# A change to a kernel

A Trainium2 kernel in raw Bass. Each change is traced through the code before it is run; then its result is given, and at the end why.

## The inputs

From the reference program:

~~~python
kernel_name = 'mk_gnn_resnorm_d4_gnn_r32_d251a2'
~~~

The reference program's inputs, by name, type and shape:

~~~text
x: float32 [3125, 128]
src: int32 [103125]
dst: int32 [103125]
edge_attr_13: float32 [103125, 13]
edge_type_64: int32 [103125]
edge_weight1: float32 [103125, 1]
L0_gnn_W: float32 [128, 128]
L0_gnn_att_src: float32 [4, 32]
L0_gnn_att_dst: float32 [4, 32]
L0_gnn_W_edge: float32 [13, 128]
L0_gnn_att_edge: float32 [4, 32]
L0_gnn_bias: float32 [128]
L0_gnn_ln_gamma: float32 [128]
L0_gnn_ln_beta: float32 [128]
L1_gnn_weight: float32 [8, 128, 128]
L1_gnn_w_comp: float32 [64, 8]
L1_gnn_h_bias: float32 [128]
L1_gnn_loop_weight: float32 [128, 128]
L2_gnn_Wq1: float32 [128, 128]
L2_gnn_bq1: float32 [128]
L2_gnn_Wk1: float32 [128, 128]
L2_gnn_bk1: float32 [128]
L2_gnn_Wv1: float32 [128, 128]
L2_gnn_bv1: float32 [128]
L2_gnn_Ws1: float32 [128, 128]
L2_gnn_bs1: float32 [128]
L2_gnn_Wq2: float32 [128, 128]
L2_gnn_bq2: float32 [128]
L2_gnn_Wk2: float32 [128, 128]
L2_gnn_bk2: float32 [128]
L2_gnn_Wv2: float32 [128, 128]
L2_gnn_bv2: float32 [128]
L2_gnn_Ws2: float32 [128, 128]
L2_gnn_bs2: float32 [128]
L3_gnn_W1: float32 [128, 128]
L3_gnn_b1: float32 [128]
L3_gnn_W2: float32 [128, 128]
L3_gnn_b2: float32 [128]
~~~

## The kernel

This version passes the check below. Parts that the changes do not touch are left out, as marked.

~~~python
from contextlib import ExitStack
import concourse.bass as bass
from concourse import mybir
ALU = mybir.AluOpType
ACT = mybir.ActivationFunctionType
AX = mybir.AxisListType
F32 = mybir.dt.float32
I32 = mybir.dt.int32
F16 = mybir.dt.float16
N = 3125
E = 103125
D = 128
BN = 121
NB = 26
NP = NB * BN
# ... lines 16 to 24 left out
PAIRS = (BN + 1) // 2
CB = 9
BANKS = -(-PAIRS // CB)
HI = 4
HBANKS = -(-NB // HI)
NT = -(-E // 128)
# ... lines 31 to 33 left out
WIN = 32
ROUND = 1.5 * 2 ** 23
def phase_semaphores(nc, ctx, name):
# ... lines 37 to 41 left out
    def sem(n):
        own.append(nc.alloc_semaphore(name=name + n))
        return own[-1]
# ... lines 45 to 63 left out
def build(nc, a, out):
    with ExitStack() as top:
        def keep(name, shape, dt=F32):
            return top.enter_context(nc.sbuf_tensor(name, shape, dt))
        X = keep("X", [BN, NB, D])
        RES = keep("RES", [BN, NB, 152])
        Q = keep("Q", [BN, NB, D])
        SKIP = keep("SKIP", [BN, NB, D])
        eye = keep("eye", [128, 128])
# ... lines 73 to 83 left out
        counts = nc.dram_tensor("counts", [NB, BN, NP], F32).ap()
# ... lines 85 to 110 left out
        with ExitStack() as ctx:
            g["dense"] = (ctx.enter_context(nc.sbuf_tensor("kT", [D, NP], F32)),
                          ctx.enter_context(nc.sbuf_tensor("qT", [D, NP], F32)),
                          ctx.enter_context(nc.sbuf_tensor("VAL", [BN, NB, D + 1], F32)))
# ... lines 115 to 121 left out
def plan_steps(nc, a, X, eye, iota, pidx, base_t, off_t, neg_t, keep_t, steps_i):
    PF = E // 128 + 1
    with ExitStack() as ctx:
        sb = lambda n, s, dt=F32: ctx.enter_context(nc.sbuf_tensor(n, s, dt))
        sem = phase_semaphores(nc, ctx, "plan")
# ... lines 127 to 129 left out
        ones = sb("ones", [128, 128])
# ... lines 131 to 140 left out
        ps = ctx.enter_context(nc.psum_tensor("ps_plan", [128, 512], F32))
        ps2 = ctx.enter_context(nc.psum_tensor("ps_plan2", [128, 512], F32))
        loaded, counted, summed, ready, spread = (sem(n) for n in ("loaded", "counted", "summed", "ready", "spread"))
# ... lines 144 to 226 left out
def project(g, name, weights, table, kind, scale=1.0, source=None):
    nc, a, X, RES, Q, SKIP, eye, cnt1 = (g[k] for k in ("nc", "a", "X", "RES", "Q", "SKIP", "eye", "cnt1"))
# ... lines 229 to 231 left out
    with ExitStack() as ctx:
        sb = lambda n, s, dt=F32: ctx.enter_context(nc.sbuf_tensor(name + n, s, dt))
        sem = phase_semaphores(nc, ctx, name)
# ... lines 235 to 248 left out
        psT = ctx.enter_context(nc.psum_tensor(name + "psT", [128, 2, 512], F32))
# ... lines 250 to 339 left out
        for sem, each in done:
            sp.wait_ge(sem, s * each)
        issue(s)
def attention_pass(g, name, table, width, H, gat):
    nc, a, RES, Q = (g[k] for k in ("nc", "a", "RES", "Q"))
    C = D // H
# ... lines 346 to 349 left out
    NC = D + 2 * H + 1 + extra
    QW = 4 if gat else D
    with ExitStack() as ctx:
        sb = lambda n, s, dt=F32: ctx.enter_context(nc.sbuf_tensor(name + n, s, dt))
        sem = phase_semaphores(nc, ctx, name)
        G = sb("G", [128, 2, T, GW])
# ... lines 356 to 360 left out
        O = sb("O", [128, T, BN])
# ... lines 362 to 371 left out
        TI = sb("TI", [128, 6, H])
        TS = sb("TS", [H, 6, 128])
        UV = sb("UV", [H, 2, 128])
        LR = sb("LR", [H, 2, 128])
# ... lines 376 to 386 left out
        psQ = ctx.enter_context(nc.psum_tensor(name + "psQ", [128, 3, 512], F32))
        psA = ctx.enter_context(nc.psum_tensor(name + "psA", [128, 512], F32))
        psT = ctx.enter_context(nc.psum_tensor(name + "psT", [128, 2, 512], F32))
        psB = ctx.enter_context(nc.psum_tensor(name + "psB", [128, 512], F32))
# ... lines 391 to 393 left out
        S = {n: sem(n) for n in names}
# ... lines 395 to 415 left out
                    sp.sem_inc(S["waited"], 1)
# ... lines 417 to 419 left out
                    sp.sem_inc(S["waited"], 1)
# ... lines 421 to 435 left out
        def _(pe):
            pe.sem_inc(S["slots_free"], 2 * NG)
            with pe.Fori(0, g["n_pairs"](pe)) as i:
                for u in range(2):
# ... lines 440 to 443 left out
                    if gat:
                        pe.wait_ge(S["spread_free"], s + 1)
                        for t in range(T):
                            mmi = nc.tensor.matmul(psQ[:, u, t * QW:(t + 1) * QW], onehot[:, t, :],
                                                   Q[:, bass.ds(blk, 1), 0:QW].rearrange("p a f -> p (a f)"), start=True, stop=True)
                        mmi.then_inc(S["spread_ready"], 1)
                    for b, tiles in enumerate(BATCH if not gat else ()):
                        pe.wait_ge(S["spread_free"], s * NG + b + 1)
                        for j, t in enumerate(tiles):
                            mmi = nc.tensor.matmul(psQ[:, b % 3, j * QW:(j + 1) * QW], onehot[:, t, :],
# ... lines 454 to 456 left out
                    for k in range(6):
                        mmi = nc.tensor.transpose(psT[0:H, k // 4, (k % 4) * 128:(k % 4 + 1) * 128], TI[:, k, :], g["eye"][:])
# ... lines 459 to 461 left out
                    for k in range(2):
                        mmi = nc.tensor.transpose(psB[:, k * H:(k + 1) * H], LR[:, k, :], g["eye"][0:H, 0:H])
                    mmi.then_inc(S["carry_turned"], 1)
                    pe.wait_ge(S["sums_free"], s + 1)
                    for b, tiles in enumerate(BATCH):
                        pe.wait_ge(S["values_ready"], s * NG + b + 1)
                        for t in tiles:
                            mmi = nc.tensor.matmul(psA[0:BN, 0:NC], O[:, t, :], G[:, u, t, vo:vo + NC],
# ... lines 470 to 631 left out
def count_neighbours(g):
    nc, a, deg, eye, iota, counts, more_i, steps_i = (
# ... lines 634 to 637 left out
    with ExitStack() as ctx:
        sb = lambda n, s, dt=F32: ctx.enter_context(nc.sbuf_tensor("cn" + n, s, dt))
        sem = phase_semaphores(nc, ctx, "cn")
        tri = sb("tri", [BN, BN])
        ones = sb("ones", [BN, BN])
        cum = sb("cum", [1, 3, NB])
        top = sb("top", [BN, 1])
# ... lines 645 to 655 left out
        L = sb("L", [128, 2, PAIRS, BN], F16)
        K = sb("K", [128, 2, PAIRS, 2 * NB], F16)
        CO = sb("CO", [BN, 2, NB, BN])
        ps = ctx.enter_context(nc.psum_tensor("cnps", [128, BANKS, 512], F32))
        psT = ctx.enter_context(nc.psum_tensor("cnpsT", [128, 512], F32))
        S = {n: sem(n) for n in ("ready", "totalled", "summed", "started", "paired", "starts_known", "tabled", "turned", "turned_out",
                                 "places_ready", "blocks_ready", "counted", "copied", "waited")}
# ... lines 663 to 698 left out
            V.tensor_tensor(cum[:, 2, :], cum[:, 1, :], cum[:, 0, :], ALU.subtract).then_inc(S["summed"], 1)
# ... lines 700 to 747 left out
        def _(pe):
# ... lines 749 to 755 left out
            for h in range(2):
# ... lines 757 to 759 left out
                mmi = nc.tensor.matmul(psT[0:n, h * 64 + NB:h * 64 + 2 * NB], pick, deg[:], start=True, stop=True)
            mmi.then_inc(S["paired"], 1)
            for k, blocks in enumerate(groups):
# ... lines 763 to 765 left out
                for i, b in enumerate(blocks):
                    for h, x in enumerate((lo, hi)):
                        mmi = nc.tensor.transpose(psT[:, (2 * i + h) * PAIRS:(2 * i + h + 1) * PAIRS],
                                                  x[:, b].rearrange("p a j -> p (a j)"), eye[0:PAIRS, 0:PAIRS])
                mmi.then_inc(S["turned"], 1)
            with pe.Fori(0, NB // 2) as i:
                for u in range(2):
                    for c, pairs in enumerate(chunks):
# ... lines 774 to 777 left out
                        for j, p in enumerate(pairs):
                            mmi = nc.tensor.matmul(ps[0:BN, c, j * 2 * NB:(j + 1) * 2 * NB], L[:, u, p, :], K[:, u, p, :],
# ... lines 780 to 802 left out
                    sp.sem_inc(S["waited"], 1)
# ... lines 804 to 807 left out
def count_neighbours_any(g):
    nc, a, counts, iota = (g[k] for k in ("nc", "a", "counts", "iota"))
    banks = [list(range(h, min(h + HI, NB))) for h in range(0, NB, HI)]
    with ExitStack() as ctx:
        sb = lambda n, s, dt=F32: ctx.enter_context(nc.sbuf_tensor("ca" + n, s, dt))
        sem = phase_semaphores(nc, ctx, "ca")
# ... lines 814 to 820 left out
        L = sb("L", [128, BN], F16)
        K = sb("K", [128, NP], F16)
        acc = sb("acc", [BN, NP])
        ps = ctx.enter_context(nc.psum_tensor("caps", [128, HBANKS, 512], F32))
        S = {n: sem(n) for n in ("keys_in", "waited", "edges_in", "hot", "counted", "added", "stored")}
# ... lines 826 to 829 left out
        def _(sp):
            sp.dma_start(keys[:], a["keys"].partition_broadcast(128)).then_inc(S["keys_in"], 16)
            sp.sem_inc(S["added"], 1)
            n = steps(sp)
            with sp.If(n > 0), sp.Fori(0, n) as s:
# ... lines 835 to 837 left out
                sp.sem_inc(S["waited"], 1)
                sp.dma_start(src[:], a["src_p"][bass.ds(e, CH)].rearrange("(p t) -> p t", p=128)).then_inc(S["edges_in"], 16)
                sp.dma_start(dst[:], a["dst_p"][bass.ds(e + 1, CH)].rearrange("(p t) -> p t", p=128)).then_inc(S["edges_in"], 16)
                sp.wait_ge(S["added"], s + 2)
                sp.sem_inc(S["waited"], 1)
                sp.dma_start(counts[bass.ds(blk, 1)].rearrange("a l n -> (a l) n"), acc[:]).then_inc(S["stored"], 16)
                sp.wait_ge(S["stored"], s * 16 + 16)
                sp.sem_inc(S["edges_in"], 1)
        @block.vector
        def _(dve):
# ... lines 848 to 853 left out
            with dve.If(n > 0), dve.Fori(0, n) as s:
# ... lines 855 to 881 left out
                for k, his in enumerate(banks):
                    c = slice(his[0] * BN, (his[-1] + 1) * BN)
                    V.scalar_tensor_tensor(out=acc[:, c], in0=acc[:, c], scalar=g["keep_t"][0:BN, sc],
                                           in1=ps[0:BN, k, 0:len(his) * BN], op0=ALU.mult, op1=ALU.add)
# ... lines 886 to 888 left out
        def _(pe):
            n = steps(pe)
            with pe.If(n > 0), pe.Fori(0, n) as s:
                for t in range(T):
                    pe.wait_ge(S["hot"], s * T + t + 1)
                    for k, his in enumerate(banks):
                        mmi = nc.tensor.matmul(ps[0:BN, k, 0:len(his) * BN], L[:], K[:, his[0] * BN:(his[-1] + 1) * BN],
                                               start=(t == 0), stop=(t == T - 1))
                    mmi.then_inc(S["counted"], 1)
def dense_sum(g, name):
    nc, RES, SKIP, counts = (g[k] for k in ("nc", "RES", "SKIP", "counts"))
    with ExitStack() as ctx:
        sem = phase_semaphores(nc, ctx, name)
        C = ctx.enter_context(nc.sbuf_tensor(name + "C", [BN, 2, NB, BN], F32))
        ps = ctx.enter_context(nc.psum_tensor(name + "ps", [128, 2, 512], F32))
        S = {n: sem(n) for n in ("waited", "summed", "taken")}
        counts_in = [sem(f"counts_in{u}") for u in range(2)]
        block = ctx.enter_context(nc.Block())
        @block.sync
        def _(sp):
            with sp.Fori(0, NB // 2) as i:
                for u in range(2):
                    sp.wait_ge(S["summed"], i * 2 + u + 1)
                    sp.sem_inc(S["waited"], 1)
                    sp.dma_start(C[:, u].rearrange("p h d -> p (h d)"),
                                 counts[bass.ds(i * 2 + u, 1)].rearrange("a l n -> (a l) n")).then_inc(counts_in[u], 16)
        @block.tensor
        def _(pe):
            pe.sem_inc(S["summed"], 2)
            with pe.Fori(0, NB // 2) as i:
                for u in range(2):
                    pe.wait_ge(counts_in[u], i * 16 + 16)
                    pe.wait_ge(S["taken"], i * 2 + u + 1)
                    for h in range(NB):
                        mmi = nc.tensor.matmul(ps[0:BN, u, 0:D], C[:, u, h, :], SKIP[:, h, :], start=(h == 0), stop=(h == NB - 1))
                    mmi.then_inc(S["summed"], 1)
        @block.vector
        def _(dve):
            dve.sem_inc(S["taken"], 2)
            with dve.Fori(0, NB // 2) as i:
                for u in range(2):
                    dve.wait_ge(S["summed"], i * 2 + u + 3)
                    nc.vector.tensor_copy(RES[:, bass.ds(i * 2 + u, 1), 0:D].rearrange("p a f -> p (a f)"),
                                          ps[0:BN, u, 0:D]).then_inc(S["taken"], 1)
            dve.drain()
def tile_tables(g):
    nc, a, eye, wide_i = (g[k] for k in ("nc", "a", "eye", "wide_i"))
    with ExitStack() as ctx:
        sb = lambda n, s, dt=F32: ctx.enter_context(nc.sbuf_tensor("tt" + n, s, dt))
        sem = phase_semaphores(nc, ctx, "tt")
        dst = sb("dst", [128, NT], I32)
        first = sb("first", [128, NT], I32)
        w = sb("w", [128, NT])
        real = sb("real", [128, NT])
        top = sb("top", [128, 1])
        one = sb("one", [1, 1])
        ps = ctx.enter_context(nc.psum_tensor("ttps", [128, 512], F32))
        loaded, reduced, turned = (sem(n) for n in ("loaded", "reduced", "turned"))
        block = ctx.enter_context(nc.Block())
        @block.sync
        def _(sp):
            sp.dma_start(dst[:], a["dst_cols"]).then_inc(loaded, 16)
            sp.dma_start(first[:], a["dst_cols"][0, :].partition_broadcast(128)).then_inc(loaded, 16)
        @block.vector
        def _(dve):
            V = nc.vector
            dve.wait_ge(loaded, 32)
            node_in_window(nc, w, dst, first)
# ... lines 957 to 961 left out
            V.tensor_reduce(top[:], w[:], AX.X, ALU.max).then_inc(reduced, 1)
            dve.wait_ge(turned, 1)
            V.tensor_reduce(one[:], ps[0:1, 0:128], AX.X, ALU.max)
# ... lines 965 to 968 left out
        def _(pe):
            pe.wait_ge(reduced, 1)
            nc.tensor.matmul(ps[0:1, 0:128], top[:], eye[:], start=True, stop=True).then_inc(turned, 1)
def node_in_window(nc, w, dst, first):
    v = lambda x: x[:, 0:NT].rearrange("p (g t) -> p g t", t=GT)
    for tiles in TB:
        t0, n = tiles[0], len(tiles)
        nc.vector.tensor_tensor(v(w)[:, :, t0:t0 + n], v(dst)[:, :, t0:t0 + n],
                                v(first)[:, :, t0:t0 + 1].broadcast_to([128, NT // GT, n]), ALU.subtract)
def relation_tiles(g, name, table):
    nc, a, RES, X, iota, eye = (g[k] for k in ("nc", "a", "RES", "X", "iota", "eye"))
    NBAS = 8
    NGR = NT // GT
    with ExitStack() as ctx:
        sb = lambda n, s, dt=F32: ctx.enter_context(nc.sbuf_tensor(name + n, s, dt))
        sem = phase_semaphores(nc, ctx, name)
        G = sb("G", [128, 2, GT, D])
        idx = sb("idx", [128, 2, GT], I32)
        dst = sb("dst", [128, NT], I32)
        first = sb("first", [128, NT], I32)
# ... lines 989 to 996 left out
        AT = sb("AT", [128, NP + WIN, NBAS])
# ... lines 998 to 1000 left out
        psW = ctx.enter_context(nc.psum_tensor(name + "psW", [128, 2, 512], F32))
        psC = ctx.enter_context(nc.psum_tensor(name + "psC", [128, 512], F32))
        psX = ctx.enter_context(nc.psum_tensor(name + "psX", [128, 2, 512], F32))
        psR = ctx.enter_context(nc.psum_tensor(name + "psR", [128, 2, 512], F32))
        S = {n: sem(n) for n in ("consts", "waited", "types_ready", "coef_made", "coef_used", "products_ready", "summed",
                                 "slots_free", "added", "x_turned", "x_copied", "rows_done", "rows_used")}
        sources_in = [sem(f"sources_in{u}") for u in range(2)]
        types_in = [sem(f"types_in{u}") for u in range(2)]
        gathered = [[sem(f"gathered{u}{b}") for b in range(len(TB))] for u in range(2)]
# ... lines 1010 to 1012 left out
        def _(sp):
            for dst_, src_ in ((dst[:], a["dst_cols"]), (first[:], a["dst_cols"][0, :].partition_broadcast(128)),
                               (wgt[:, 0:NT], a["weight_cols"]), (wc[:], a["L1_gnn_w_comp"]),
                               (bases[:], a["L1_gnn_weight"].rearrange("b i o -> i b o")), (loopw[:], a["L1_gnn_loop_weight"])):
                sp.dma_start(dst_, src_).then_inc(S["consts"], 16)
            sp.dma_start(typ[:, 0, :], a["type_p"][0:GT * 128].partition_broadcast(64)).then_inc(types_in[0], 16)
            with sp.Fori(0, NGR // 2) as i:
                for u in range(2):
                    sp.wait_ge(S["types_ready"], i * 2 + u + 1)
                    sp.wait_ge(S["slots_free"], (i * 2 + u) * NBT + NBT)
                    sp.sem_inc(S["waited"], 1)
                    sp.dma_start(idx[:, u, :], a["src_cols"][:, bass.ds((i * 2 + u) * GT, GT)]).then_inc(sources_in[u], 16)
                    sp.dma_start(typ[:, 1 - u, :], a["type_p"][bass.ds((i * 2 + u + 1) * (GT * 128), GT * 128)].partition_broadcast(64)
                                 ).then_inc(types_in[1 - u], 16)
        @block.gpsimd
        def _(pool):
            with pool.Fori(0, NGR // 2) as i:
                for u in range(2):
                    pool.wait_ge(sources_in[u], i * 16 + 16)
                    for b, tiles in enumerate(TB):
                        pool.wait_ge(S["slots_free"], (i * 2 + u) * NBT + (b + 1))
                        pool.sem_inc(S["waited"], 1)
# ... lines 1035 to 1039 left out
        def _(pe):
            pe.sem_inc(S["slots_free"], 2 * NBT)
            pe.wait_ge(S["consts"], 96)
            onehot = tyo[:].rearrange("r (t p) -> r t p", p=128)
            def coefficients():
                for t in range(GT):
                    mmi = nc.tensor.matmul(psC[:, t * NBAS:(t + 1) * NBAS], onehot[:, t, :], wc[:], start=True, stop=True)
                mmi.then_inc(S["coef_made"], 1)
            pe.wait_ge(S["types_ready"], 2)
            coefficients()
            with pe.Fori(0, NGR // 2) as i:
                for u in range(2):
                    for b, tiles in enumerate(TB):
# ... lines 1053 to 1057 left out
                        for j, t in enumerate(tiles):
                            mmi = nc.tensor.matmul(psW[:, p, 0:WIN * NBAS], G[:, u, t, :],
                                                   CO[:, p, j].rearrange("p w b -> p (w b)"), start=(j == 0), stop=(t == tiles[-1]))
                        mmi.then_inc(S["summed"], 1)
                        pe.wait_ge(S["summed"], k)
                        pe.sem_inc(S["slots_free"], 1)
# ... lines 1064 to 1067 left out
            for b in range(NB + 1):
                if b < NB:
                    if b >= 2:
                        pe.wait_ge(S["x_copied"], b - 1)
                    nc.tensor.transpose(psX[:, b % 2, 0:BN], X[:, b, :], eye[0:BN, 0:BN]).then_inc(S["x_turned"], 1)
# ... lines 1073 to 1090 left out
        def _(dve):
            V = nc.vector
            dve.sem_inc(S["types_ready"], 1)
            dve.wait_ge(S["consts"], 96)
            node_in_window(nc, w, dst, first)
# ... lines 1096 to 1099 left out
            def match_targets(u, gt):
                V.tensor_tensor(OW[:, u], iota[:, 0:WIN].unsqueeze(1).broadcast_to([128, GT, WIN]),
                                w[:, gt].unsqueeze(2).broadcast_to([128, GT, WIN]), ALU.is_equal)
            def weigh(u, gt):
                V.tensor_tensor(coef[:, u], psC[:, 0:GT * NBAS].rearrange("p (t b) -> p t b", b=NBAS),
                                wgt[:, gt].unsqueeze(2).broadcast_to([128, GT, NBAS]), ALU.mult).then_inc(S["coef_used"], 1)
            def products(u, b, p):
                t0, n = TB[b][0], len(TB[b])
                V.tensor_tensor(CO[:, p, 0:n], OW[:, u, t0:t0 + n, :].unsqueeze(3).broadcast_to([128, n, WIN, NBAS]),
                                coef[:, u, t0:t0 + n, :].unsqueeze(2).broadcast_to([128, n, WIN, NBAS]),
# ... lines 1110 to 1119 left out
            dve.sem_inc(S["added"], 2)
            with dve.Fori(0, NGR // 2) as i:
                for u in range(2):
                    later = bass.ds((i * 2 + u + 1) * GT, GT)
# ... lines 1124 to 1126 left out
                    for b, tiles in enumerate(TB):
# ... lines 1128 to 1133 left out
                        base = dve.value_load(first[0:1, bass.ds((i * 2 + u) * GT + tiles[0], 1)], min_val=0, max_val=N - 1)
                        at = AT[:, bass.ds(base, WIN), :].rearrange("p w b -> p (w b)")
                        dve.wait_ge(S["summed"], k + 1)
                        V.tensor_tensor(at, at, psW[:, p, 0:WIN * NBAS], ALU.add).then_inc(S["added"], 1)
# ... lines 1138 to 1141 left out
            for b in range(NB):
                dve.wait_ge(S["rows_done"], b + 1)
                V.tensor_copy(RES[:, b, 0:D], psR[0:BN, b % 2, 0:D]).then_inc(S["rows_used"], 1)
            dve.drain()
def relation_pass(g, name, table):
    nc, a, RES, X = (g[k] for k in ("nc", "a", "RES", "X"))
    NBAS = 8
    HB = NBAS // 2
    with ExitStack() as ctx:
        sb = lambda n, s, dt=F32: ctx.enter_context(nc.sbuf_tensor(name + n, s, dt))
        sem = phase_semaphores(nc, ctx, name)
        G = sb("G", [128, T, D])
# ... lines 1154 to 1161 left out
        O = sb("O", [128, T, BN])
# ... lines 1163 to 1168 left out
        psA = ctx.enter_context(nc.psum_tensor(name + "psA", [128, 2, 512], F32))
        psC = ctx.enter_context(nc.psum_tensor(name + "psC", [128, 512], F32))
        psX = ctx.enter_context(nc.psum_tensor(name + "psX", [128, 512], F32))
        psR = ctx.enter_context(nc.psum_tensor(name + "psR", [128, 512], F32))
        S = {n: sem(n) for n in ("consts", "waited", "edges_in", "edges_used", "slots_free", "types_ready", "coef_made", "products_ready",
                                 "products_used", "sums_done", "sums_free", "block_ready", "block_turned", "block_copied", "rows_done",
                                 "rows_used")}
        gathered = [sem(f"gathered{b}") for b in range(NG)]
        block = ctx.enter_context(nc.Block())
        @block.sync
        def _(sp):
            sp.dma_start(wc[:], a["L1_gnn_w_comp"]).then_inc(S["consts"], 16)
            sp.dma_start(bases[:], a["L1_gnn_weight"].rearrange("b i o -> i b o")).then_inc(S["consts"], 16)
            sp.dma_start(loopw[:], a["L1_gnn_loop_weight"]).then_inc(S["consts"], 16)
# ... lines 1183 to 1186 left out
        def _(pool):
            with pool.If(g["is_wide"](pool) > 0), pool.Fori(0, g["n_steps"](pool)) as s:
                pool.wait_ge(S["edges_in"], s * 64 + 64)
                for b, tiles in enumerate(BATCH):
                    pool.wait_ge(S["slots_free"], s * NG + b + 1)
                    pool.sem_inc(S["waited"], 1)
# ... lines 1193 to 1197 left out
        def _(pe):
            pe.sem_inc(S["slots_free"], NG)
            pe.wait_ge(S["consts"], 48)
            with pe.If(g["is_wide"](pe) > 0), pe.Fori(0, g["n_steps"](pe)) as s:
                pe.wait_ge(S["types_ready"], s + 1)
                onehot = tyo[:].rearrange("r (p t) -> r t p", t=T)
                for t in range(T):
                    mmi = nc.tensor.matmul(psC[:, t * NBAS:(t + 1) * NBAS], onehot[:, t, :], wc[:], start=True, stop=True)
                mmi.then_inc(S["coef_made"], 1)
                pe.wait_ge(S["block_ready"], s + 1)
                nc.tensor.transpose(psX[:, 0:BN], XB[:], g["eye"][0:BN, 0:BN]).then_inc(S["block_turned"], 1)
                pe.wait_ge(S["sums_free"], s + 1)
                for b, tiles in enumerate(BATCH):
                    pe.wait_ge(gathered[b], s * (16 * len(tiles)) + 16 * len(tiles))
                    for t in tiles:
                        pe.wait_ge(S["products_ready"], s * T + t + 1)
                        for k in range(2):
                            mmi = nc.tensor.matmul(psA[:, k, 0:HB * BN], G[:, t, :],
                                                   CO[:, t % 4, k * HB:(k + 1) * HB, :].rearrange("p b d -> p (b d)"),
                                                   start=(t == 0), stop=(t == T - 1))
                        mmi.then_inc(S["products_used"], 1)
                    pe.wait_ge(S["products_used"], s * T + tiles[-1] + 1)
                    pe.sem_inc(S["slots_free"], 1)
                mmi = nc.tensor.matmul(psR[0:1, 0:1], wc[0:1, 0:1], wc[0:1, 0:1], start=True, stop=True)
                mmi.then_inc(S["sums_done"], 1)
# ... lines 1223 to 1228 left out
        def _(dve):
# ... lines 1230 to 1232 left out
            dve.sem_inc(S["sums_free"], 1)
            dve.sem_inc(S["rows_used"], 1)
            with dve.If(g["is_wide"](dve) > 0), dve.Fori(0, g["n_steps"](dve)) as s:
                blk = dve.value_load(g["steps_i"][0:1, bass.ds(s, 1)], min_val=0, max_val=NB - 1)
                sc = bass.ds(s, 1)
                dve.wait_ge(S["edges_in"], s * 64 + 64)
                V.tensor_scalar(tyo[:], typ[:], g["iota_p"][0:64, 0:1], None, ALU.is_equal).then_inc(S["types_ready"], 1)
                V.tensor_copy(XB[:], X[:, bass.ds(blk, 1), :].rearrange("p a f -> p (a f)")).then_inc(S["block_ready"], 1)
                V.tensor_scalar(dstf[:], dst3[:], g["base_t"][:, sc], None, ALU.subtract)
                dve.drain()
                V.tensor_tensor(O[:], g["iota"][:, 0:BN].unsqueeze(1).broadcast_to([128, T, BN]),
                                dstf[:, 1:T + 1].unsqueeze(2).broadcast_to([128, T, BN]), ALU.is_equal)
                dve.wait_ge(S["coef_made"], s + 1)
                V.tensor_tensor(coef[:], psC[:, 0:T * NBAS].rearrange("p (t b) -> p t b", b=NBAS),
                                wgt[:].unsqueeze(2).broadcast_to([128, T, NBAS]), ALU.mult).then_inc(S["edges_used"], 1)
                dve.drain()
                for t in range(T):
                    if t >= 4:
                        dve.wait_ge(S["products_used"], s * T + t - 3)
                    V.tensor_tensor(CO[:, t % 4], O[:, t:t + 1, :].broadcast_to([128, NBAS, BN]),
                                    coef[:, t, :].unsqueeze(2).broadcast_to([128, NBAS, BN]), ALU.mult).then_inc(S["products_ready"], 1)
# ... lines 1254 to 1262 left out
                dve.sem_inc(S["sums_free"], 1)
                dve.sem_inc(S["rows_used"], 1)
                dve.wait_ge(S["rows_done"], s + 1)
                V.tensor_copy(RES[:, bass.ds(blk, 1), 0:D].rearrange("p a f -> p (a f)"), psR[0:BN, 0:D]).then_inc(S["rows_used"], 1)
                dve.drain()
def project_turned(g, name, c, source):
    nc, a, Q, SKIP, eye, dense = (g[k] for k in ("nc", "a", "Q", "SKIP", "eye", "dense"))
    kT, qT, VAL = dense
    with ExitStack() as ctx:
        sb = lambda n, s, dt=F32: ctx.enter_context(nc.sbuf_tensor(name + n, s, dt))
        sem = phase_semaphores(nc, ctx, name)
# ... lines 1274 to 1277 left out
        psX = ctx.enter_context(nc.psum_tensor(name + "psX", [128, 2, 512], F32))
        psY = ctx.enter_context(nc.psum_tensor(name + "psY", [128, 2, 512], F32))
        psZ = ctx.enter_context(nc.psum_tensor(name + "psZ", [128, 2, 512], F32))
        loaded, turned, copied, made, used = (sem(n) for n in ("loaded", "turned", "copied", "made", "used"))
        block = ctx.enter_context(nc.Block())
        @block.sync
        def _(sp):
            for i, n in enumerate("kqvs"):
# ... lines 1286 to 1290 left out
                    sp.dma_start(bias[:, (i - 2) * D:(i - 1) * D], b.partition_broadcast(BN)).then_inc(loaded, 16)
        @block.tensor
        def _(pe):
            pe.wait_ge(loaded, 128)
            for b in range(NB + 1):
                if b < NB:
                    if b >= 2:
                        pe.wait_ge(copied, b - 1)
                    nc.tensor.transpose(psX[:, b % 2, 0:BN], source[:, b, 0:D], eye[0:BN, 0:BN]).then_inc(turned, 1)
                if b >= 1:
                    u = (b - 1) % 2
                    pe.wait_ge(copied, b)
                    if b >= 3:
                        pe.wait_ge(used, b - 2)
                    nc.tensor.matmul(psY[0:BN, u, 0:2 * D], xT[:, u, :], w[:, 2:4, :].rearrange("p a f -> p (a f)"),
                                     start=True, stop=True)
                    for i in range(2):
                        mmi = nc.tensor.matmul(psZ[:, u, i * BN:(i + 1) * BN], w[:, i, :], xT[:, u, :], start=True, stop=True)
                    mmi.then_inc(made, 1)
        @block.scalar
        def _(act):
            for b in range(NB):
                act.wait_ge(turned, b + 1)
                if b >= 2:
                    act.wait_ge(made, b - 1)
                nc.scalar.copy(xT[:, b % 2, :], psX[:, b % 2, 0:BN]).then_inc(copied, 1)
        @block.vector
        def _(dve):
            V = nc.vector
            V.memset(VAL[:, :, D:D + 1], 1.0)
            dve.wait_ge(loaded, 128)
            for b in range(NB):
                u = b % 2
                at = slice(b * BN, (b + 1) * BN)
                dve.wait_ge(made, b + 1)
                V.tensor_tensor(VAL[:, b, 0:D], psY[0:BN, u, 0:D], bias[:, 0:D], ALU.add)
                V.tensor_tensor(SKIP[:, b, :], psY[0:BN, u, D:2 * D], bias[:, D:2 * D], ALU.add)
                V.tensor_scalar(kT[:, at], psZ[:, u, 0:BN], col[:, 0:1], None, ALU.add)
                V.tensor_scalar(qT[:, at], psZ[:, u, BN:2 * BN], col[:, 1:2], float(D) ** -0.5, ALU.add,
                                ALU.mult).then_inc(used, 1)
            dve.drain()
def dense_attention(g, name):
    nc, RES, eye, counts, dense = (g[k] for k in ("nc", "RES", "eye", "counts", "dense"))
    kT, qT, VAL = dense
# ... lines 1335 to 1345 stand in the diff
        ones = sb("ones", [BN, BN])
        big = sb("big", [BN, 1])
# ... lines 1348 to 1457 stand in the diff
    with ExitStack() as ctx:
        sb = lambda n, s, dt=F32: ctx.enter_context(nc.sbuf_tensor(name + n, s, dt))
        sem = phase_semaphores(nc, ctx, name)
        mean = sb("mean", [BN, NB])
        var = sb("var", [BN, NB])
        tmp = sb("tmp", [BN, NB, D])
        row = {n: sb(n, [BN, D]) for n in loads}
        sm = sb("sm", [BN, NB, 32])
        loaded, asked, rooted, stored = (sem(n) for n in ("loaded", "asked", "rooted", "stored"))
        block = ctx.enter_context(nc.Block())
        @block.sync
        def _(sp):
            for n in loads:
                sp.dma_start(row[n][:], a[n].partition_broadcast(BN)).then_inc(loaded, 16)
            if store is not None:
                sp.wait_ge(asked, n_sqrt + 1)
                src, dst = store
                full = N // BN
                sp.dma_start(dst[0:full * BN].rearrange("(b p) f -> p b f", p=BN), src[:, 0:full, :]).then_inc(stored, 16)
                sp.dma_start(dst[full * BN:N], src[0:N - full * BN, full, :]).then_inc(stored, 16)
                sp.wait_ge(stored, 32)
        @block.scalar
        def _(act):
            k = 0
            if exps:
                act.wait_ge(asked, 1)
                nc.scalar.activation(sm[:, :, 0:exps], sm[:, :, 0:exps], ACT.Exp).then_inc(rooted, 1)
                k = 1
            for i in range(n_sqrt):
                act.wait_ge(asked, k + i + 1)
                nc.scalar.activation(var[:], var[:], ACT.Sqrt).then_inc(rooted, 1)
        @block.vector
        def _(dve):
            dve.wait_ge(loaded, 16 * len(loads)) if loads else None
            work(dve, nc.vector, row, mean, var, tmp, sm, asked, rooted)
            dve.drain()
            nc.vector.memset(sm[:, :, 31:32], 0.0).then_inc(asked, 1)
def rows_of(x):
    return x[:].unsqueeze(1).broadcast_to([BN, NB, D])
def gat_finish(g):
    nc, X, RES, Q, SKIP, cnt1 = (g[k] for k in ("nc", "X", "RES", "Q", "SKIP", "cnt1"))
    H, C = 4, 32
    def work(dve, V, row, mean, var, tmp, sm, asked, rooted):
        dr = dve.drain
        b4 = lambda x: x.broadcast_to([BN, NB, H])
        plain = D + 2 * H + 1
        V.tensor_copy(cnt1[:], RES[:, :, plain + 4])
        V.tensor_copy(g["deg"][:], RES[:, :, plain + 4])
# ... lines 1506 to 1511 left out
        V.tensor_tensor(al, RES[:, :, plain:plain + 4], b4(mean[:].unsqueeze(2)), ALU.mult)
# ... lines 1513 to 1517 left out
        V.scalar_tensor_tensor(out=al, in0=al, scalar=0.2, in1=al, op0=ALU.mult, op1=ALU.max)
        dr()
        m = sm[:, :, 12:16]
        V.tensor_tensor(m, RES[:, :, D + H:D + 2 * H], al, ALU.max)
        dr()
        V.tensor_tensor(sm[:, :, 0:4], RES[:, :, D + H:D + 2 * H], m, ALU.subtract)
        V.tensor_tensor(sm[:, :, 4:8], al, m, ALU.subtract)
# ... lines 1525 to 1528 left out
        V.tensor_tensor(den, RES[:, :, D:D + H], sm[:, :, 0:4], ALU.mult)
# ... lines 1530 to 1539 left out
        for h in range(H):
            hs = slice(h * C, (h + 1) * C)
            V.tensor_tensor(tmp[:, :, hs], RES[:, :, hs], sm[:, :, h:h + 1].broadcast_to([BN, NB, C]), ALU.mult)
            V.tensor_tensor(SKIP[:, :, hs], SKIP[:, :, hs], sm[:, :, 4 + h:5 + h].broadcast_to([BN, NB, C]), ALU.mult)
        dr()
        y = RES[:, :, 0:D]
# ... lines 1546 to 1556 left out
        V.scalar_tensor_tensor(out=X[:], in0=y, scalar=0.0, in1=X[:], op0=ALU.max, op1=ALU.add)
# ... lines 1558 to 1563 left out
def relation_finish(g):
    nc, X, RES = (g[k] for k in ("nc", "X", "RES"))
    def work(dve, V, row, mean, var, tmp, sm, asked, rooted):
        y = RES[:, :, 0:D]
        V.tensor_tensor(y, y, rows_of(row["L1_gnn_h_bias"]), ALU.add)
        dve.drain()
        V.scalar_tensor_tensor(out=X[:], in0=y, scalar=0.0, in1=X[:], op0=ALU.max, op1=ALU.add)
# ... lines 1571 to 1573 left out
def transformer_finish(g, name, H, last):
    nc, X, RES, SKIP = (g[k] for k in ("nc", "X", "RES", "SKIP"))
    C = D // H
    def work(dve, V, row, mean, var, tmp, sm, asked, rooted):
        den = sm[:, :, 0:H]
        V.tensor_scalar(den, RES[:, :, D:D + H], 1e-16, None, ALU.add)
# ... lines 1580 to 1582 left out
        y = RES[:, :, 0:D]
        for h in range(H):
            V.tensor_tensor(RES[:, :, h * C:(h + 1) * C], RES[:, :, h * C:(h + 1) * C],
                            sm[:, :, h:h + 1].broadcast_to([BN, NB, C]), ALU.mult)
# ... lines 1587 to 1589 left out
        if last:
# ... lines 1591 to 1593 left out
    finish_parts(g, name, work, (), n_sqrt=1 if last else 0)
def gcn_finish(g, name, bias, out):
    nc, X, RES, SKIP, cnt1 = (g[k] for k in ("nc", "X", "RES", "SKIP", "cnt1"))
    def work(dve, V, row, mean, var, tmp, sm, asked, rooted):
        y = RES[:, :, 0:D]
        V.tensor_tensor(y, y, SKIP[:], ALU.add)
        dve.drain()
        V.tensor_tensor(y, y, cnt1[:].unsqueeze(2).broadcast_to([BN, NB, D]), ALU.mult)
# ... lines 1602 to 1611 left out
def kernel(**inputs):
# ... lines 1613 to 1623 left out
    arrays = {
# ... lines 1625 to 1634 left out
        "eye": np.eye(128, dtype=np.float32),
# ... lines 1636 to 1649 left out
~~~

## The check

Each version is built for the chip and then run in the instruction-level simulator with its race detector on. The run must end, and the outputs must be finite and agree with the reference within bounds. A version can fail by a data race, a semaphore race, a deadlock, NaN or inf, wrong values, a read of memory that it has not written, or a refusal by the build. The simulator fills memory that was never written with NaN and refuses most reads of bytes that still belong to an earlier tile. The race detector takes semaphore waits and drains, with what follows from them, as order. Queue order serves between TensorE's matmuls and transposes, except in the row-tile case below; on another engine it does not order a compute instruction's write after an earlier compute instruction's read, whatever the distance. It also counts as data races, when nothing orders them, two engines on one PSUM bank and 32-partition quadrant, reads included; two matmuls from different row tiles of one tiling mode into one bank and quadrant; and two Pool instructions in which different Q7 cores both read or both write the same 16 partitions, the cores being counted from each operand's start partition. A wait on an engine's compute instruction covers its earlier compute instructions. Most reads of SBUF or PSUM bytes last written under another tensor's name are refused, padding included.

## Change 1, to the kernel above

~~~diff
--- before.py
+++ after.py
@@ -1335,11 +1335,12 @@
     banks = [list(range(h, min(h + HI, NB))) for h in range(0, NB, HI)]
     parts = [(0, 7), (7, 14), (14, 20), (20, 26)]
     NQ = len(parts)
+    RING = 4
     with ExitStack() as ctx:
         sb = lambda n, s, dt=F32: ctx.enter_context(nc.sbuf_tensor(name + n, s, dt))
         sem = phase_semaphores(nc, ctx, name)
-        C = sb("C", [BN, 2, NB, BN])
-        Z = sb("Z", [BN, 2, NB, BN])
+        C = sb("C", [BN, RING, NB, BN])
+        Z = sb("Z", [BN, RING, NB, BN])
         tops = sb("tops", [BN, BN])
         top = sb("top", [BN, 1])
         diag = sb("diag", [BN, BN])
@@ -1348,110 +1349,104 @@
         psS = ctx.enter_context(nc.psum_tensor(name + "psS", [128, HBANKS, 512], F32))
         psM = ctx.enter_context(nc.psum_tensor(name + "psM", [128, 512], F32))
         turned_top, spread_top, sums = psM[0:BN, 0:BN], psM[0:BN, BN:2 * BN], psM[0:BN, 2 * BN:2 * BN + D + 1]
-        S = {n: sem(n) for n in ("consts", "waited", "masked", "scored", "scores_taken", "maxed", "max_turned", "diag_ready",
+        S = {n: sem(n) for n in ("consts", "masked", "scored", "scores_taken", "maxed", "max_turned", "diag_ready",
                                  "spread", "shifted", "exped", "weighted", "summed", "sums_taken")}
-        counts_in = [sem(f"counts_in{u}") for u in range(2)]
+        counts_in = [sem(f"counts_in{u}") for u in range(RING)]
         block = ctx.enter_context(nc.Block())
-        def over_blocks(eng, body):
-            body(0, 0, True, False)
-            with eng.Fori(0, NB // 2 - 1) as i:
-                body(i * 2 + 1, 1, False, False)
-                body(i * 2 + 2, 0, False, False)
-            body(NB - 1, 1, False, True)
         @block.sync
         def _(sp):
-            for u in range(2):
-                sp.dma_start(C[:, u].rearrange("p h d -> p (h d)"), counts[u]).then_inc(counts_in[u], 16)
-            with sp.Fori(0, NB // 2 - 1) as i:
-                for u in range(2):
-                    sp.wait_ge(S["weighted"], (i * 2 + u) * NQ + NQ)
-                    sp.sem_inc(S["waited"], 1)
-                    sp.dma_start(C[:, u].rearrange("p h d -> p (h d)"),
-                                 counts[bass.ds(i * 2 + u + 2, 1)].rearrange("a l n -> (a l) n")).then_inc(counts_in[u], 16)
+            for b in range(NB):
+                u = b % RING
+                if b >= RING:
+                    sp.wait_ge(S["weighted"], (b - RING) * NQ + NQ)
+                sp.dma_start(C[:, u].rearrange("p h d -> p (h d)"), counts[b]).then_inc(counts_in[u], 16)
         @block.tensor
         def _(pe):
-            def sum_values(b, u):
+            def score(b):
+                for c, his in enumerate(banks):
+                    if b >= 1:
+                        pe.wait_ge(S["scores_taken"], (b - 1) * HBANKS + (c + 1))
+                    for j, h in enumerate(his):
+                        mmi = nc.tensor.matmul(psS[0:BN, c, j * BN:(j + 1) * BN], kT[:, h * BN:(h + 1) * BN],
+                                               qT[:, b * BN:(b + 1) * BN], start=True, stop=True)
+                    mmi.then_inc(S["scored"], 1)
+            def sum_values(b):
+                if b >= 1:
+                    pe.wait_ge(S["sums_taken"], b)
                 for q, (h0, h1) in enumerate(parts):
                     pe.wait_ge(S["weighted"], b * NQ + (q + 1))
                     for h in range(h0, h1):
-                        mmi = nc.tensor.matmul(sums, Z[:, u, h, :], VAL[:, h, :], start=(h == 0), stop=(h == NB - 1))
+                        mmi = nc.tensor.matmul(sums, Z[:, b % RING, h, :], VAL[:, h, :], start=(h == 0), stop=(h == NB - 1))
                 mmi.then_inc(S["summed"], 1)
-            def body(b, u, first, last):
-                for c, his in enumerate(banks):
-                    if not first:
-                        pe.wait_ge(S["scores_taken"], (b - 1) * HBANKS + (c + 1))
-                    for j, h in enumerate(his):
-                        at = qT[:, b * BN:(b + 1) * BN] if first or last else qT[:, bass.ds(b * BN, BN)]
-                        mmi = nc.tensor.matmul(psS[0:BN, c, j * BN:(j + 1) * BN], kT[:, h * BN:(h + 1) * BN], at, start=True, stop=True)
-                    mmi.then_inc(S["scored"], 1)
-                if not first:
-                    pe.wait_ge(S["shifted"], b * NQ)
-                    sum_values(b - 1, 1 - u)
-                    pe.wait_ge(S["sums_taken"], b)
-                pe.wait_ge(S["maxed"], b + 1)
-                nc.tensor.transpose(turned_top, tops[:], eye[0:BN, 0:BN]).then_inc(S["max_turned"], 1)
-                pe.wait_ge(S["diag_ready"], b + 1)
-                nc.tensor.matmul(spread_top, ones[:], diag[:], start=True, stop=True).then_inc(S["spread"], 1)
             pe.wait_ge(S["consts"], 1)
-            over_blocks(pe, body)
-            pe.wait_ge(S["shifted"], NB * NQ)
-            sum_values(NB - 1, 1)
+            score(0)
+            for b in range(NB + 3):
+                if b >= 3:
+                    sum_values(b - 3)
+                if 1 <= b <= NB:
+                    pe.wait_ge(S["diag_ready"], b)
+                    nc.tensor.matmul(spread_top, ones[:], diag[:], start=True, stop=True).then_inc(S["spread"], 1)
+                if b + 1 < NB:
+                    score(b + 1)
+                if b < NB:
+                    pe.wait_ge(S["maxed"], b + 1)
+                    nc.tensor.transpose(turned_top, tops[:], eye[0:BN, 0:BN]).then_inc(S["max_turned"], 1)
         @block.scalar
         def _(act):
-            def mask(u):
+            def mask(b):
+                u = b % RING
+                act.wait_ge(counts_in[u], (b // RING) * 16 + 16)
                 nc.scalar.activation(Z[:, u], C[:, u], ACT.Relu, bias=big[:], scale=-BIG).then_inc(S["masked"], 1)
-            def body(b, u, first, last):
-                if not last:
-                    if not first:
-                        act.wait_ge(S["summed"], b)
-                    act.wait_ge(counts_in[1 - u], b * 8 + 16 if not u else b * 8 + 24)
-                    mask(1 - u)
-                for q, (h0, h1) in enumerate(parts):
-                    act.wait_ge(S["shifted"], b * NQ + (q + 1))
-                    nc.scalar.activation(Z[:, u, h0:h1, :], Z[:, u, h0:h1, :], ACT.Exp).then_inc(S["exped"], 1)
             act.wait_ge(S["consts"], 1)
-            act.wait_ge(counts_in[0], 16)
             mask(0)
-            over_blocks(act, body)
+            for b in range(NB + 1):
+                if b + 1 < NB:
+                    if b >= 3:
+                        act.wait_ge(S["summed"], b - 2)
+                    mask(b + 1)
+                if b >= 1:
+                    u = (b - 1) % RING
+                    for q, (h0, h1) in enumerate(parts):
+                        act.wait_ge(S["shifted"], (b - 1) * NQ + (q + 1))
+                        nc.scalar.activation(Z[:, u, h0:h1, :], Z[:, u, h0:h1, :], ACT.Exp).then_inc(S["exped"], 1)
         @block.gpsimd
         def _(pool):
-            def body(b, u, first, last):
+            for b in range(NB):
+                u = b % RING
                 for q, (h0, h1) in enumerate(parts):
                     pool.wait_ge(S["exped"], b * NQ + (q + 1))
                     nc.gpsimd.tensor_tensor(Z[:, u, h0:h1, :], Z[:, u, h0:h1, :], C[:, u, h0:h1, :], ALU.mult).then_inc(S["weighted"], 1)
-            over_blocks(pool, body)
         @block.vector
         def _(dve):
             V = nc.vector
-            def take_sums(b, at):
-                dve.wait_ge(S["summed"], b + 1)
-                V.tensor_copy(at, sums).then_inc(S["sums_taken"], 1)
-            def body(b, u, first, last):
-                dve.wait_ge(S["masked"], b + 1)
-                for c, his in enumerate(banks):
-                    z = Z[:, u, his[0]:his[-1] + 1, :].rearrange("p h d -> p (h d)")
-                    dve.wait_ge(S["scored"], b * HBANKS + (c + 1))
-                    V.tensor_tensor(z, psS[0:BN, c, 0:len(his) * BN], z, ALU.subtract).then_inc(S["scores_taken"], 1)
-                dve.drain()
-                V.tensor_reduce(tops[:], Z[:, u].rearrange("p h d -> p d h"), AX.X, ALU.max).then_inc(S["maxed"], 1)
-                if last:
-                    take_sums(b - 1, RES[:, b - 1, 0:D + 1])
-                elif not first:
-                    take_sums(b - 1, RES[:, bass.ds(b - 1, 1), 0:D + 1].rearrange("p a f -> p (a f)"))
-                dve.wait_ge(S["max_turned"], b + 1)
-                V.tensor_reduce(top[:], turned_top, AX.X, ALU.max)
-                dve.drain()
-                V.tensor_scalar(diag[:], eye[0:BN, 0:BN], top[:], None, ALU.mult).then_inc(S["diag_ready"], 1)
-                dve.wait_ge(S["spread"], b + 1)
-                for h0, h1 in parts:
-                    V.tensor_tensor(Z[:, u, h0:h1, :], Z[:, u, h0:h1, :],
-                                    spread_top.unsqueeze(1).broadcast_to([BN, h1 - h0, BN]), ALU.subtract).then_inc(S["shifted"], 1)
             V.memset(ones[:], 1.0)
             V.memset(big[:], BIG)
             dve.drain()
             dve.sem_inc(S["consts"], 1)
-            over_blocks(dve, body)
-            take_sums(NB - 1, RES[:, NB - 1, 0:D + 1])
+            for b in range(NB + 3):
+                if b < NB:
+                    u = b % RING
+                    dve.wait_ge(S["masked"], b + 1)
+                    for c, his in enumerate(banks):
+                        z = Z[:, u, his[0]:his[-1] + 1, :].rearrange("p h d -> p (h d)")
+                        dve.wait_ge(S["scored"], b * HBANKS + (c + 1))
+                        V.tensor_tensor(z, psS[0:BN, c, 0:len(his) * BN], z, ALU.subtract).then_inc(S["scores_taken"], 1)
+                    dve.drain()
+                if 1 <= b <= NB:
+                    dve.wait_ge(S["max_turned"], b)
+                    V.tensor_reduce(top[:], turned_top, AX.X, ALU.max)
+                    dve.drain()
+                    V.tensor_scalar(diag[:], eye[0:BN, 0:BN], top[:], None, ALU.mult).then_inc(S["diag_ready"], 1)
+                if b < NB:
+                    V.tensor_reduce(tops[:], Z[:, u].rearrange("p h d -> p d h"), AX.X, ALU.max).then_inc(S["maxed"], 1)
+                if 1 <= b <= NB:
+                    dve.wait_ge(S["spread"], b)
+                    for h0, h1 in parts:
+                        V.tensor_tensor(Z[:, (b - 1) % RING, h0:h1, :], Z[:, (b - 1) % RING, h0:h1, :],
+                                        spread_top.unsqueeze(1).broadcast_to([BN, h1 - h0, BN]), ALU.subtract).then_inc(S["shifted"], 1)
+                if b >= 3:
+                    dve.wait_ge(S["summed"], b - 2)
+                    V.tensor_copy(RES[:, b - 3, 0:D + 1], sums).then_inc(S["sums_taken"], 1)
             dve.drain()
 def finish_parts(g, name, work, loads=(), n_sqrt=0, store=None, exps=None):
     nc, a = g["nc"], g["a"]
~~~

### Trace

1. Hunks in order.
- `RING = 4`; `C` and `Z` go from 2 slots to 4, shape [121, 4, 26, 121] F32.
- `S` loses `waited`; `counts_in` becomes four semaphores; `over_blocks` is removed and every loop is unrolled.
- sync: loads into slot `b % 4`, gated by `weighted` of block b-4.
- tensor: `score` into `psS` (7 banks), `sum_values` into `psM`, run three blocks late; the waits on `shifted` are gone.
- scalar: masks one block ahead with a `summed` wait; Exp runs one block late.
- gpsimd: the same multiply, unrolled.
- vector: top reduction, spread and shift of block b-1 are interleaved with block b; sums are taken for b-3.

2. Space. `C` and `Z` each take 4·26·121·4 = 50336 bytes, 100672 together. The printed long-lived tensors are X 13312, RES 15808, Q 13312, SKIP 13312, eye 512, kT and qT 12584 each, and VAL 13416, in all 94840. Small tiles of this phase add about 1460. The sum is 196972 bytes of about 208 KiB (usable by the Trainium skill's SBUF page). The kept tensors of lines 73 to 83 are left out, so the total cannot be formed; about 16000 bytes remain for them. PSUM is unchanged: `HBANKS` = ceil(26/4) = 7 banks plus one for `psM`, 8 in all.

3. Loads. Is slot reuse safe? Block 4 goes to slot 0 after `weighted` ≥ 0·4+4, so Pool has finished reading `C` slot 0. That implies Exp of block 0, and so its mask, which read `C`, is done. Block 25 goes to slot 1 after `weighted` ≥ 21·4+4 = 88. The mask waits `(b // RING) * 16 + 16`: block 4 waits 32 and block 25 waits 7·16 = 112, and slot 1 receives blocks 1, 5, ..., 25, which is seven loads and 112. Two loads of one slot are separated by the `weighted` chain. This closes.

4. Z reuse. mask(4) stands in Act trip 3 behind `summed` ≥ 1, after `sum_values(0)` read slot 0. mask(25) in trip 24 waits `summed` ≥ 22, after block 21. The lines `if b >= 3: act.wait_ge(S["summed"], b - 2)` close this.

5. Is there a cycle? Trip 0: PE scores block 0; DVE subtracts and emits `maxed` 1; PE scores block 1 as `scores_taken` arrives, then transposes, `max_turned` 1. Trip 1: DVE subtracts block 1, then takes max_turned 1, gives `diag_ready` 1, then `maxed` 2, then waits `spread` 1. PE's trip 1 gives `spread` 1 after `diag_ready` 1, then score(2), then the transpose after `maxed` 2. Trip 3: `sum_values(0)` needs `weighted` 4, which comes from the shift in DVE trip 1 and Exp in Act trip 1. mask(4) needs `summed` 1. None waits on a later step. Last trip 28: `sum_values(25)` needs `weighted` 104 = 26·4 and `sums_taken` 25, given at the end of DVE trip 27. No deadlock.

6. `tops`, `top` and `diag`. The DVE reduction into `tops` for block b follows `dve.wait_ge(S["max_turned"], b)`, so the transpose of block b-1 has read it. `diag` of block b-1 is read by the spread matmul, and DVE waits `spread` b before the next write. `top` is drained before use. These close.

7. The `psM` bank. `turned_top` is columns 0:121, `spread_top` 121:242, `sums` 242:371: one bank, partitions 0 to 120. By the Trainium skill's PSUM page, TensorE writing and VectorE reading one bank and quadrant at once collide even at disjoint columns, so every PE write here has to be ordered against every DVE read.

8. Trip 1, the shift against the transpose. DVE order: `maxed` reaches 2 at `V.tensor_reduce(tops[:], ...)`, then `dve.wait_ge(S["spread"], 1)`, then four subtracts reading `spread_top`. PE order: spread matmul, `score(2)`, `pe.wait_ge(S["maxed"], 2)`, then `nc.tensor.transpose(turned_top, ...)`. Does any wait put this transpose after the shift? `maxed` 2 precedes the shift. score(2) waits `scores_taken` up to 1·7+7 = 14, which the subtracts earlier in DVE trip 1 supply. In the other direction the shift waits only `spread` 1, raised before the transpose. So the transpose of block 1 and the shift of block 0 are unordered in both directions, in one bank and the same quadrants.

9. Could score(2) merely delay the transpose enough? It lies between them on PE, but a duration is not a wait, and the detector takes only waits and drains as order. The suspicion is followed to a failure. The same pair recurs for b = 1 to 25.

10. Trip 3, the top reduction against the sums. After the transpose of block 2, which raises `max_turned` 3, PE goes straight to `sum_values(0)`, whose waits are `weighted` 1 to 4; these derive from the shift in DVE trip 1. DVE trip 3 does `wait_ge(S["max_turned"], 3)` and reads `turned_top`. Its first wait on `summed` stands at the end of that trip. In a middle trip b = 10, `sum_values(7)` waits `sums_taken` 7, raised at the end of DVE trip 9, again before the read in trip 10. Formerly `sum_values` came on PE after the wait on `diag_ready` that follows this read of `turned_top`; now it stands ahead of that wait. This is a second unordered pair in the bank.

11. Accumulation bits. `sum_values` is contiguous in PE order, so no other `start=True` falls inside its group; a later clear touches bits, not data. The sums copy itself against the spread or transpose: `sum_values(0)` in PE trip 3 is followed by the spread matmul for block 2, gated by `diag_ready` 3, while the copy stands at the end of DVE trip 3 after the wait on `spread` 3. The next transpose, after `maxed` 4, is again not ordered with that copy, a third instance. Values would stay right in simulation, as the columns are disjoint.

12. Weighing: no cycle, and slot reuse is ordered. The `psM` bank is written by PE while DVE reads it, with no ordering wait, first at the transpose of block 1 against the shift of block 0. It holds on every schedule as a missing order. Space is the only remaining doubt ahead of it, and the printed sum leaves room. The forecast is a data race through a PSUM bank conflict.

Verdict before the run: it fails with a data race (chance of passing: 4 in 100).

### Result

The version failed with a data race.

~~~text
PsumBankConflict: PSUM bank conflict (core 0): PE WRITE(e22psM) and the earlier DVE READ(e22psM) both use PSUM bank 7, partitions 0-31, and nothing orders them: the earlier instruction is DVE instruction #5351 and engine PE is only synchronized with DVE instructions through #5347.
Prior Instruction I-10154 : DVE TensorTensor out=[dt.float32@e22Z_set+2420:[[12584, 121], [1, 726]]] in=[dt.float32@e22Z_set+2420:[[12584, 121], [1, 726]], dt.float32@e22psM_set+121:[[512, 121], [0, 6], [1, 121]]] op=AluOpType.subtract  update:S[e22shifted]++1
Current Instruction I-7948 :  PE Matmult wait:S[e22maxed]>=2 out=[dt.float32@e22psM_set:[[512, 121], [1, 121]]] in=[dt.float32@eye_set:[[128, 121], [1, 121]], dt.float32@e22tops_set:[[121, 121], [1, 121]]] start_tensor_calc=True stop_tensor_calc=True is_transpose=True tile_size=(128, 128) tile_position=(0, 0)  update:S[e22max_turned]++1
~~~

## Why change 1 failed

Another version passed the same check. Against the failing version (the hunks that bear on the fault; one other is left out):

~~~diff
--- before.py
+++ after.py
@@ -1336,6 +1336,7 @@
     parts = [(0, 7), (7, 14), (14, 20), (20, 26)]
     NQ = len(parts)
     RING = 4
+    SBANKS = 6
     with ExitStack() as ctx:
         sb = lambda n, s, dt=F32: ctx.enter_context(nc.sbuf_tensor(name + n, s, dt))
         sem = phase_semaphores(nc, ctx, name)
@@ -1346,9 +1347,10 @@
         diag = sb("diag", [BN, BN])
         ones = sb("ones", [BN, BN])
         big = sb("big", [BN, 1])
-        psS = ctx.enter_context(nc.psum_tensor(name + "psS", [128, HBANKS, 512], F32))
+        psS = ctx.enter_context(nc.psum_tensor(name + "psS", [128, SBANKS, 512], F32))
+        psT = ctx.enter_context(nc.psum_tensor(name + "psT", [128, 512], F32))
         psM = ctx.enter_context(nc.psum_tensor(name + "psM", [128, 512], F32))
-        turned_top, spread_top, sums = psM[0:BN, 0:BN], psM[0:BN, BN:2 * BN], psM[0:BN, 2 * BN:2 * BN + D + 1]
+        turned_top, spread_top, sums = psT[0:BN, 0:BN], psT[0:BN, BN:2 * BN], psM[0:BN, 0:D + 1]
         S = {n: sem(n) for n in ("consts", "masked", "scored", "scores_taken", "maxed", "max_turned", "diag_ready",
                                  "spread", "shifted", "exped", "weighted", "summed", "sums_taken")}
         counts_in = [sem(f"counts_in{u}") for u in range(RING)]
@@ -1362,12 +1364,13 @@
                 sp.dma_start(C[:, u].rearrange("p h d -> p (h d)"), counts[b]).then_inc(counts_in[u], 16)
         @block.tensor
         def _(pe):
-            def score(b):
-                for c, his in enumerate(banks):
-                    if b >= 1:
-                        pe.wait_ge(S["scores_taken"], (b - 1) * HBANKS + (c + 1))
-                    for j, h in enumerate(his):
-                        mmi = nc.tensor.matmul(psS[0:BN, c, j * BN:(j + 1) * BN], kT[:, h * BN:(h + 1) * BN],
+            def score(b, first, last):
+                for c in range(first, last):
+                    k = b * HBANKS + c
+                    if k >= SBANKS:
+                        pe.wait_ge(S["scores_taken"], k - SBANKS + 1)
+                    for j, h in enumerate(banks[c]):
+                        mmi = nc.tensor.matmul(psS[0:BN, k % SBANKS, j * BN:(j + 1) * BN], kT[:, h * BN:(h + 1) * BN],
                                                qT[:, b * BN:(b + 1) * BN], start=True, stop=True)
                     mmi.then_inc(S["scored"], 1)
             def sum_values(b):
@@ -1387,10 +1391,14 @@
                     pe.wait_ge(S["diag_ready"], b)
                     nc.tensor.matmul(spread_top, ones[:], diag[:], start=True, stop=True).then_inc(S["spread"], 1)
                 if b + 1 < NB:
-                    score(b + 1)
+                    score(b + 1, 0, SBANKS)
                 if b < NB:
                     pe.wait_ge(S["maxed"], b + 1)
+                    if b >= 1:
+                        pe.wait_ge(S["shifted"], b * NQ)
                     nc.tensor.transpose(turned_top, tops[:], eye[0:BN, 0:BN]).then_inc(S["max_turned"], 1)
+                if b + 1 < NB:
+                    score(b + 1, SBANKS, HBANKS)
         @block.scalar
         def _(act):
             def mask(b):
@@ -1430,7 +1438,7 @@
                     for c, his in enumerate(banks):
                         z = Z[:, u, his[0]:his[-1] + 1, :].rearrange("p h d -> p (h d)")
                         dve.wait_ge(S["scored"], b * HBANKS + (c + 1))
-                        V.tensor_tensor(z, psS[0:BN, c, 0:len(his) * BN], z, ALU.subtract).then_inc(S["scores_taken"], 1)
+                        V.tensor_tensor(z, psS[0:BN, (b * HBANKS + c) % SBANKS, 0:len(his) * BN], z, ALU.subtract).then_inc(S["scores_taken"], 1)
                     dve.drain()
                 if 1 <= b <= NB:
                     dve.wait_ge(S["max_turned"], b)
~~~

`turned_top`, `spread_top` and `sums` are all slices of the one bank `psM`. In DVE trip 1 the order is `V.tensor_reduce(tops[:], ...)`, which raises `maxed` to 2, then `dve.wait_ge(S["spread"], b)`, then four subtracts reading `spread_top`. PE, after the spread matmul and `score(2)`, waits only `maxed` ≥ 2 before `nc.tensor.transpose(turned_top, ...)`. That wait covers DVE up to the reduction, so nothing orders the transpose after the shifts.

The message agrees. `Z_set+2420` is 20·121, slot 0, six rows: the part (20, 26) of block 0, DVE #5351, while PE is synchronised only through #5347, four instructions earlier.

The passing kernel had `pe.wait_ge(S["shifted"], b * NQ)` and `pe.wait_ge(S["sums_taken"], b)` ahead of the transpose. The change dropped the first and moved the second into `sum_values`, for an older block.

The repair restores `pe.wait_ge(S["shifted"], b * NQ)` before the transpose and gives `sums` its own bank. `SBANKS = 6` and the `% SBANKS` indexing free that bank. The reported pair is cured by order, since `turned_top` and `spread_top` still share the bank `psT`; the separation removes the pairs with `sums`.

The deciding rule is in the check and the message, and the Trainium skill's PSUM page states it for silicon: a TensorE write and a VectorE read in one bank and quadrant at once raise `PSUM_COLLISION`, even at disjoint columns, and reads come back wrong. A run on a chip can return wrong data or that error whenever the two overlap (not run).

The trace in hindsight. Step 8 decided it: `maxed` 2 precedes the shift, and the transpose waits for nothing later. The message names exactly that pair, narrowed to the last of the four subtracts. Recounted: 196972 bytes, `weighted` 88 and 104, `counts_in` 112, `scores_taken` 14 all hold.

Steps 10 and 11 named two further unordered pairs: the sums matmuls against the top reduction, and the sums copy against the next transpose. No run shows either, but the code supports both; the passing version has neither, since `sums` sits alone in `psM`. Step 2 left space open because of left-out tensors; the result settles it, since the kernel built and ran.

To carry over. When a pipelining change removes or moves a PE wait, list every DVE read of each PSUM bank that PE writes and find the wait that puts the write after it, even where columns differ. A semaphore raised before the read, such as `maxed` here, does not cover it.
